# A change to a kernel

A Trainium2 kernel in raw Bass. Each change is traced through the code before it is run; then its result is given, and at the end why.

## The inputs

The reference program's inputs, by name, type and shape:

~~~text
L0_attn_x: float32 [8, 512, 128]
L0_attn_W_in: float32 [128, 1056]
L0_attn_A_log: float32 [32]
L0_attn_dt_bias: float32 [32]
L0_attn_B_norm_bias: float32 [1, 64]
L0_attn_C_norm_bias: float32 [1, 64]
L0_attn_W_out: float32 [256, 128]
L0_ffn_W_r: float32 [128, 128]
L0_ffn_W_k: float32 [128, 128]
L0_ffn_W_v: float32 [128, 128]
L0_ffn_mu_r: float32 [128]
L0_ffn_mu_k: float32 [128]
~~~

## The kernel

This version passes the check below. Parts that the changes do not touch are left out, as marked.

~~~python
from contextlib import ExitStack
import numpy as np
import concourse.bass as bass
from concourse import mybir
F32 = mybir.dt.float32
F32R = mybir.dt.float32r
I32 = mybir.dt.int32
ALU = mybir.AluOpType
ACT = mybir.ActivationFunctionType
AX_X = mybir.AxisListType.X
B, T, D = 8, 512, 128
L = 64
NC_ = T // L
NQ = B // 2
NT = NC_ * NQ
H, P, R, N = 32, 8, 2, 64
DI = H * P
G3 = R + 1
O_BC, O_Z, O_X, O_S = 0, G3 * N, G3 * N + DI, G3 * N + DI + DI * R
NS = 3 * H
# ... lines 21 to 24 left out
SCALE2_INV = float(N * R)
MAGIC = 1.5 * 2.0 ** 23
TWO_PI_HI = 6.28125
TWO_PI_LO = float(2 * np.pi - 6.28125)
# ... lines 29 to 58 stand in the diff
    with ctx:
        def sb(name, *shape, dt=F32):
            return ctx.enter_context(nc.sbuf_tensor(name, list(shape), dt))
        def sem(name):
            return ctx.enter_context(nc.semaphore(name))
        def at(buf, i):
            if isinstance(i, int):
                return buf[:, i, :]
            return buf[:, bass.ds(i, 1), :].rearrange("p a n -> p (a n)")
        def wait_past(eng, semaphore, value):
            if not isinstance(value, int) or value > 0:
                eng.wait_ge(semaphore, value)
        def steps(eng, n, body, first=1):
            for k in range(first):
                body(k)
            with eng.Fori(first, n) as k:
                body(k)
# ... lines 76 to 88 left out
        bcb_sb = sb("bcb_sb", 128, G3 * N)
# ... lines 90 to 92 left out
        dt_all = sb("dt_all", 128, NT, H)
        g_all = sb("g_all", 128, NT, H)
        b_all = sb("b_all", 128, NT, H)
        bnext = sb("bnext", 128, NT, H)
        la_all = sb("la_all", 128, NT, H)
# ... lines 98 to 104 stand in the diff
        csq_all = sb("csq_all", 128, NT, 1)
        tokc = sb("tokc", 128, 8, NT)
        halfn = sb("halfn", 128, 8)
        epst = sb("epst", 128, 4)
        one = sb("one", 128, 1)
        def ps(n):
            return ctx.enter_context(nc.psum_tensor(f"bank{n}", [128, 512], F32))
        bank = [ps(n) for n in range(3)]
        scores = ctx.enter_context(nc.psum_tensor("scores", [128, R, 512], F32))
        bank += [scores[:, r, :] for r in range(R)] + [ps(n) for n in range(5, 8)]
        def c_(name):
            return cm[:, CONSTS.index(name), :]
# ... lines 117 to 133 left out
        v2, s2, p2, g2 = (sem("tables_" + n) for n in ("vector", "scalar", "tensor", "pool"))
# ... lines 135 to 139 left out
                .rearrange("p (t h) -> p t h", h=H)
        pre3 = scratch(0)
# ... lines 142 to 147 stand in the diff
            return buf[:].rearrange("p t h -> p (t h)")
        x_hi = sb("x_hi", 128, 2, 128, dt=F32R)
        x_lo = sb("x_lo", 128, 2, 128, dt=F32R)
# ... lines 151 to 192 stand in the diff
        fnb = sb("fnb", 128, 2 * NQ)
        mean_o = sb("mean_o", 128, NQ)
# ... lines 195 to 208 left out
        C = {n: sem("c_" + n) for n in cnames}
# ... lines 210 to 262 left out
        def _(pool):
# ... lines 264 to 282 left out
            def lower_part(n, par):
                pool.wait_ge(S["x_hi"], n + 1)
                if not isinstance(n, int) or n >= 2:
                    pool.wait_ge(S["x_ps"], n - 1)
                    pool.wait_ge(S["zbc_ps"], n - 1)
                nc.gpsimd.tensor_tensor(x_lo[:, par], at(xnT_all, n), x_hi[:, par].bitcast(F32),
                                        ALU.subtract).then_inc(S["x_lo"], 1)
# ... lines 290 to 296 left out
            for j in range(2):
                t = slice(16 * j, 16 * j + 16)
                pool.wait_ge(g2, 1 + j)
                nc.gpsimd.tensor_tensor(b_all[:, t], dt_all[:, t], g_all[:, t], ALU.subtract).then_inc(g2, 1)
# ... lines 301 to 335 stand in the diff
                nc.gpsimd.tensor_tensor(st[:, q].rearrange("p (h e) -> p h e", e=P),
# ... lines 337 to 385 stand in the diff
            with pool.If(fl > 0):
# ... lines 387 to 396 left out
                nc.gpsimd.tensor_tensor(x_all[:, rows], o_all[:, rows], x_all[:, rows], ALU.add).then_inc(C["x1"], 1)
# ... lines 398 to 418 left out
        def _(act):
            act.wait_ge(s_a, 32)
            nc.scalar.activation(negA[:], negA[:], ACT.Exp).then_inc(s2, 1)
            def copy_in(n, par):
                if not isinstance(n, int) or n >= 2:
                    act.wait_ge(S["x_ps"], n - 1)
                    act.wait_ge(S["zbc_ps"], n - 1)
                    act.wait_ge(S["x_lo"], n - 1)
                nc.scalar.activation(x_hi[:, par], at(xnT_all, n), ACT.Copy).then_inc(S["x_hi"], 1)
# ... lines 428 to 463 left out
            for j in range(2):
                act.wait_ge(p2, P_CUM[j])
                nc.scalar.activation(ec_all[:, 16 * j:16 * j + 16].rearrange("p t h -> p (t h)"), bank[4 + j][:],
                                     ACT.Exp, scale=flag[:, 0:1]).then_inc(s2, 1)
                nc.scalar.activation(eg_all[:, 16 * j:16 * j + 16].rearrange("p t h -> p (t h)"), bank[4 + j][:],
                                     ACT.Exp, scale=flag[:, 1:2]).then_inc(s2, 1)
            act.wait_ge(g2, B_AT)
# ... lines 471 to 482 stand in the diff
                t = slice(16 * j, 16 * j + 16)
                act.wait_ge(v2, ANG_AT[j])
                for slot in slots:
                    src, scale, bias = ((turns, -1.0, halfpi[:, 0:1]), (ang_in, -1.0, 0.0), (ang_in, 1.0, 0.0),
# ... lines 487 to 490 left out
            def squares(n, par):
# ... lines 492 to 495 left out
                for r in range(R):
                    cols = slice(2 * r * N, (2 * r + 1) * N)
                    nc.scalar.activation(junk[:, cols], bank[0][:, cols], ACT.Square,
# ... lines 499 to 526 stand in the diff
                nc.scalar.activation(yt[:].rearrange("p k m -> p (k m)"), bank[6][:, 0:DI], ACT.Copy).then_inc(S["yt_sb"], 1)
            def late_ysq(i, par):
                act.wait_ge(S["ysq_done"], i)
                act.wait_ge(S["y_ready"], i + 1)
                nc.scalar.activation(junk_y[:], y[:, par], ACT.Square, scale=float(DI) ** -0.5,
                                     accum_out=at(ysq_all, i)).then_inc(S["ysq_done"], 1)
# ... lines 533 to 569 stand in the diff
                    wait_past(act, C["tr_ps"], k)
                nc.scalar.activation(xn2[:, q], at(x_all, k * NQ + q), ACT.Identity, scale=frs[:, q:q + 1],
# ... lines 572 to 577 stand in the diff
            late_ysq(NT - 1, (NT - 1) % 2)
            late_o(NT - 1)
            def chunk(k, par):
                if has(k, 1):
                    act.wait_ge(C["r_ps"], k)
                    wait_past(act, C["f"], (k - 1) * NQ)
                    nc.scalar.activation(th[:].rearrange("p q d -> p (q d)"), bank[2][:], ACT.Tanh,
                                         scale=0.5).then_inc(C["th"], 1)
# ... lines 586 to 613 left out
        def _(pe):
            pe.wait_ge(s_c, 16)
            pe.wait_ge(s_w, 16)
            def first_phase(k):
# ... lines 618 to 621 left out
                        mm = nc.tensor.transpose(bank[j][:, (t % 4) * 128:(t % 4) * 128 + 128], xn8[:, t], c_("ident"))
                    mm.then_inc(a_tr, 1)
                for j in range(2):
# ... lines 625 to 627 left out
                    for t in range(4 * j, 4 * j + 4):
                        mm = nc.tensor.matmul(bank[2 + j][:, (t % 4) * NS:(t % 4) * NS + NS], xt8[:, t], w_sb[:, O_S:],
# ... lines 630 to 633 left out
            def project_bc(n, par):
                pe.wait_ge(S["x_hi"], n + 1)
                pe.wait_ge(S["x_lo"], n + 1)
                pe.wait_ge(S["z_silu"], n)
                for k, (a, b) in enumerate(parts):
                    mm = nc.tensor.matmul(bank[0][:, 0:O_X], a[:, par], b[:, 0:O_X], start=(k == 0), stop=(k == 2))
                mm.then_inc(S["zbc_ps"], 1)
# ... lines 641 to 647 stand in the diff
            pe.wait_ge(s_split, 2)
            pe.wait_ge(a_ev, 2 * NT // AK)
            project_x(0, 0)
            project_bc(0, 0)
            pe.wait_ge(s_c2, 16)
            lf = la_all[:].rearrange("p t h -> p (t h)")
            E = NQ * H
            for j in range(2):
                pe.wait_ge(v2, LA_AT - 1 + j)
                nc.tensor.matmul(bank[4 + j][:], c_("centre"), lf[:, 512 * j:512 * j + 512], start=True,
                                 stop=True).then_inc(p2, 1)
# ... lines 659 to 671 stand in the diff
                nc.tensor.matmul(bank[6 + j][:], c_("tri"), mt[:, 512 * j:512 * j + 512], start=True, stop=False)
                pe.wait_ge(v2, PRE_AT - NC_ // 2 * (1 - j))
# ... lines 674 to 728 stand in the diff
                    nc.tensor.matmul(scores[:, 1, 0:1], c_("ident"), one[:], start=True, stop=True)
                def token(t):
# ... lines 731 to 747 stand in the diff
                for k in range(2):
                    mm = nc.tensor.transpose(bank[6][:, k * 128:k * 128 + 128], y[:, par, k * 128:k * 128 + 128],
                                             c_("ident"))
                mm.then_inc(S["yt_ps"], 1)
            def y_out(i):
                pe.wait_ge(S["yt_sb"], i + 1)
# ... lines 754 to 787 stand in the diff
            pe.wait_ge(s2, F_AT)
# ... lines 789 to 793 left out
            def chunk(k, par):
# ... lines 795 to 798 left out
                        mm = nc.tensor.transpose(bank[0][:, q * 128:q * 128 + 128], xn2[:, q], c_("ident"))
# ... lines 800 to 827 left out
        def _(dve):
# ... lines 829 to 932 left out
            cols_of = lambda j: slice(512 * j, 512 * j + 512)
            whole_turns(0)
            low_turns(0)
# ... lines 936 to 1021 stand in the diff
                    vec.tensor_tensor(sk[:].rearrange("p (h e) -> p h e", e=P), st[:, q].rearrange("p (h e) -> p h e", e=P),
                                      fk[:].unsqueeze(2).broadcast_to([128, H, P]), ALU.mult).then_inc(G["s1"], 1)
                    dve.wait_ge(G["y_ps"], n + 1)
# ... lines 1025 to 1030 left out
                    vec.tensor_tensor(st[:, q], bank[5][:, 0:DI], sk[:], ALU.add).then_inc(G["st"], 1)
                steps(dve, L, token, first=1 if isinstance(i, int) and i == 0 else 0)
                dve.wait_ge(G["yk"], (i + 1) * L)
            def stats(i):
                vec.bn_stats(at(ost_all, i), at(o_all, i)).then_inc(S["ost_done"], 1)
# ... lines 1036 to 1062 left out
            def norm_bias(k):
                dve.wait_ge(C["pow"], k + 1)
# ... lines 1065 to 1133 stand in the diff
            with dve.If(fl > 0):
# ... lines 1135 to 1137 left out
            def chunk(k, par):
# ... lines 1139 to 1187 left out
    bb, cb = np.asarray(L0_attn_B_norm_bias).reshape(-1), np.asarray(L0_attn_C_norm_bias).reshape(-1)
# ... lines 1189 to 1208 left out
~~~

## The check

Each version is built for the chip and then run in the instruction-level simulator with its race detector on. The run must end, and the outputs must be finite and agree with the reference within bounds. A version can fail by a data race, a semaphore race, a deadlock, NaN or inf, wrong values, a read of memory that it has not written, or a refusal by the build. The simulator fills memory that was never written with NaN and refuses most reads of bytes that still belong to an earlier tile.

## Change 1, to the kernel above

~~~diff
--- before.py
+++ after.py
@@ -29,30 +29,29 @@
 PI_IN = 3.1415925
 MOM = 6
 FLAG_AT = 6
-S_A, S_LN, S_CUM, F_AT, TABLES_AT = 1, 3, 7, 12, 21
+S_A, S_LN, S_CUM, F_AT, TABLES_AT = 1, 3, 7, 10, 19
 MIN_AT, SIG_AT, CLIP_AT, LA_AT, DTSUM_AT, MT_AT, PRE_AT = 2, 3, 5, 7, 8, 9, 17
-ANG_AT, EG_AT = (23, 30), 27
+ANG_AT = (23, 29)
 G_AT, B_AT, WSUM_AT = 2, 5, 6
-P_CUM, P_LATE, P_EARLY, P_ANG = (1, 2), (3, 6), (4, 7), (5, 8)
+P_CUM, P_DECAY, P_ANG = (1, 2), (3, 5), (4, 6)
 FAC_POW = MOM + 3
-CONSTS = ["ident", "strict", "tri", "ones", "centre", "late", "early", "shift", "edge", "hot"]
+CONSTS = ["ident", "masks", "tri", "ones", "centre", "other", "late", "early", "hot"]
 def constants():
     k, m = np.arange(128)[:, None], np.arange(128)[None, :]
     same, kl, ml = k // L == m // L, k % L, m % L
     mid = L // 2 - 1
     mats = {
         "ident": k == m,
-        "strict": kl < ml,
+        "masks": np.where(m < L, kl < ml, kl == ml),
         "tri": same & (kl <= ml),
         "ones": same,
-        "late": same & (kl > mid),
-        "early": same & (kl <= mid),
-        "shift": same & (kl == ml + 1),
-        "edge": same & (kl == 0) & (ml == L - 1),
+        "other": ~same,
+        "late": ~same & (kl > mid),
+        "early": ~same & (kl <= mid),
         "hot": (kl == m) & (m < L),
     }
     mats = {n: v.astype(np.float32) for n, v in mats.items()}
-    mats["centre"] = mats["tri"] - mats["early"]
+    mats["centre"] = mats["tri"] - (same & (kl <= mid)).astype(np.float32)
     return np.concatenate([mats[n] for n in CONSTS], axis=1).astype(np.float32)
 def build(nc, x, w_in, a_log, dt_bias, bc_bias, w_out, w_r, w_k, w_v, mu, consts, out, force_general=False):
     ctx = ExitStack()
@@ -98,7 +97,7 @@
         ec_all = sb("ec_all", 128, NT, H)
         eg_all = sb("eg_all", 128, NT, H)
         f_all = sb("f_all", 128, NT, H)
-        r_all = sb("r_all", 128, NT, H)
+        w2_all = sb("w2_all", 128, NT, 2, H)
         cs_all = sb("cs_all", 128, NT, 4 * H)
         ost_all = sb("ost_all", 128, NT, 6)
         ysq_all = sb("ysq_all", 128, NT, 1)
@@ -142,6 +141,14 @@
         turns = scratch(1)
         ang = scratch(2)
         ang_in = scratch(3)
+        def within(n):
+            return not isinstance(n, int) or 0 <= n < NT
+        def w2_of(n):
+            if isinstance(n, int):
+                return w2_all[:, n].rearrange("p a h -> p (a h)")
+            return w2_all[:, bass.ds(n, 1)].rearrange("p t a h -> p (t a h)")
+        def half(h):
+            return slice(64 * h, 64 * h + 64)
         def carries(i):
             return not isinstance(i, int) or i < NT - NQ
         def flat(buf):
@@ -151,42 +158,34 @@
         w_hi = sb("w_hi", 128, O_S, dt=F32R)
         w_lo = sb("w_lo", 128, O_S, dt=F32R)
         s_split = sem("w_split")
-        bc = sb("bc", 128, 2, G3 * N)
+        bc = sb("bc", 128, G3 * N)
         rot = sb("rot", 128, G3, 2, 2, H)
-        turned_bc = sb("turned_bc", 128, 2, G3, N)
-        xs = sb("xs", 128, 2, DI * R)
-        zs = sb("zs", 128, 2, DI)
+        turned_bc = sb("turned_bc", 128, NQ, G3, N)
+        zs = sb("zs", 128, NQ, DI)
         junk = sb("junk", 128, G3 * N)
         junk_y = sb("junk_y", 128, DI)
         msb = sb("msb", 128, 2, R)
         mse = sb("mse", 128, R)
         rb = sb("rb", 128, 2, R)
-        wx = sb("wx", 128, 2, H, R)
+        wx = sb("wx", 128, 2, 2, H * R)
         x1 = sb("x1", 128, 2, DI * R)
-        prod = sb("prod", 128, R, N)
-        cb = sb("cb", 128, R)
-        cbr = sb("cbr", 128, 2, R)
-        d0 = sb("d0", 128, DI)
-        d1 = sb("d1", 128, DI)
-        dg = sb("dg", 128, 2, DI)
-        bt = sb("bt", 128, 2, 128)
-        sg = sb("sg", 128, R, L)
+        xg = sb("xg", 128, 2, DI * R)
+        bt = sb("bt", 128, 2, 2, 128)
+        sg = sb("sg", 128, 2, R, L)
         st = sb("st", 128, NQ, DI)
         sp = sb("sp", 128, DI)
-        ya = sb("ya", 128, DI)
-        ys = sb("ys", 128, DI)
         y = sb("y", 128, 2, DI)
         yt = sb("yt", 128, 2, 128)
-        oh = sb("oh", 128, 2, 128)
-        xk = sb("xk", 128, 2, DI * R)
+        oh = sb("oh", 128, 128)
+        xk = sb("xk", 128, DI * R)
         fk = sb("fk", 128, H)
         sk = sb("sk", 128, DI)
         yk = sb("yk", 128, DI)
         names = ("x_hi x_lo zbc_ps x_ps bc_ready rotated bc_turned x_silu z_silu sq_done mse_ready rb_ready w_ready "
-                 "x1_ready prod_ready cb_ready cbr_ready d0_ready d1_ready dg_ready t_ps t_sb sg_ps sg_ready p_ps "
-                 "p_added st_ready st_scaled y_ps ya_ready ys_ready y_ready ysq_done yt_ps yt_sb o_ps o_sb ost_done st_zero").split()
+                 "zec_ready x1_ready xg_ready t_ps t_sb sg_ps sg_ready p_ps p_added st_ready y_ps y_ready ysq_done "
+                 "yt_ps yt_sb o_ps o_sb ost_done st_zero weights").split()
         S = {n: sem(n) for n in names}
-        G = {n: sem("g_" + n) for n in ("oh x1k fk_ps fk_sb s1 y_ps yk p_ps st zero done".split())}
+        G = {n: sem("g_" + n) for n in ("oh x1k fk_ps fk_sb s1 y_ps yk p_ps st zero own".split())}
         fst = sb("fst", 128, 2 * NQ, 6)
         fmo = sb("fmo", 128, 6, 2 * NQ)
         frs = sb("frs", 128, 2 * NQ)
@@ -301,35 +300,25 @@
             pool.wait_ge(s_bn, 4 * 16)
             nc.gpsimd.tensor_tensor(bnext[:], bnext[:], g_all[:], ALU.add).then_inc(g2, 1)
             def early(n, par):
-                pool.wait_ge(S["bc_ready"], n + 1)
-                pool.wait_ge(S["cb_ready"], n)
-                nc.gpsimd.tensor_tensor(prod[:], bc[:, par].rearrange("p (g n) -> p g n", g=G3)[:, 0:G3:2],
-                                        bc[:, par, N:2 * N].unsqueeze(1).broadcast_to([128, R, N]),
-                                        ALU.mult).then_inc(S["prod_ready"], 1)
                 pool.wait_ge(S["sq_done"], n + 1)
                 nc.gpsimd.tensor_tensor(mse[:], msb[:, par], epst[:, 0:R], ALU.add).then_inc(S["mse_ready"], 1)
                 pool.wait_ge(S["mse_ready"], n + 1)
                 nc.gpsimd.tensor_tensor(rb[:, par], mse[:], halfn[:, 0:R], ALU.pow).then_inc(S["rb_ready"], 1)
                 pool.wait_ge(S["rb_ready"], n + 1)
                 if not isinstance(n, int) or n >= 2:
-                    pool.wait_ge(S["x1_ready"], n - 1)
+                    pool.wait_ge(S["xg_ready"], n - 1)
                 if isinstance(n, int) and n == 0:
-                    pool.wait_ge(v2, EG_AT)
-                nc.gpsimd.tensor_tensor(wx[:, par], at(eg_all, n).unsqueeze(2).broadcast_to([128, H, R]),
-                                        rb[:, par].unsqueeze(1).broadcast_to([128, H, R]),
+                    pool.wait_ge(S["weights"], 2)
+                nc.gpsimd.tensor_tensor(wx[:, par].rearrange("p a (h r) -> p (a h) r", r=R),
+                                        w2_of(n).unsqueeze(2).broadcast_to([128, 2 * H, R]),
+                                        rb[:, par].unsqueeze(1).broadcast_to([128, 2 * H, R]),
                                         ALU.mult).then_inc(S["w_ready"], 1)
-                pool.wait_ge(S["cb_ready"], n + 1)
-                if not isinstance(n, int) or n >= 2:
-                    pool.wait_ge(S["d1_ready"], n - 1)
-                nc.gpsimd.tensor_tensor(cbr[:, par], cb[:], rb[:, par], ALU.mult).then_inc(S["cbr_ready"], 1)
-            def own_weight(n, par):
-                pool.wait_ge(S["d1_ready"], n + 1)
-                if not isinstance(n, int) or n >= 2:
-                    pool.wait_ge(S["ys_ready"], n - 1)
-                nc.gpsimd.tensor_tensor(dg[:, par].rearrange("p (h e) -> p h e", e=P),
-                                        d1[:].rearrange("p (h e) -> p h e", e=P),
-                                        at(g_all, n).unsqueeze(2).broadcast_to([128, H, P]),
-                                        ALU.mult).then_inc(S["dg_ready"], 1)
+            def decayed_z(n, q):
+                pool.wait_ge(S["z_silu"], n + 1)
+                nc.gpsimd.tensor_tensor(zs[:, q].rearrange("p (h e) -> p h e", e=P),
+                                        zs[:, q].rearrange("p (h e) -> p h e", e=P),
+                                        at(ec_all, n).unsqueeze(2).broadcast_to([128, H, P]),
+                                        ALU.mult).then_inc(S["zec_ready"], 1)
             def state(i, q):
                 pool.wait_ge(S["p_added"], i + 1)
                 pool.wait_ge(S["y_ps"], i + 1)
@@ -337,49 +326,36 @@
                                         sp[:].rearrange("p (h e) -> p h e", e=P),
                                         at(f_all, i).unsqueeze(2).broadcast_to([128, H, P]),
                                         ALU.mult).then_inc(S["st_ready"], 1)
-            def gated(i, par):
-                pool.wait_ge(S["ys_ready"], i + 1)
-                pool.wait_ge(S["z_silu"], i + 1)
-                if not isinstance(i, int) or i >= 2:
-                    pool.wait_ge(S["yt_ps"], i - 1)
-                    pool.wait_ge(S["ysq_done"], i - 1)
-                nc.gpsimd.tensor_tensor(y[:, par], ys[:], zs[:, par], ALU.mult).then_inc(S["y_ready"], 1)
             def factors(c):
                 cols = slice(c * 2 * NQ, (c + 1) * 2 * NQ)
                 nc.gpsimd.tensor_tensor(tokc[:, 7, cols], tokc[:, 6, cols], halfn[:, 0:2 * NQ],
                                         ALU.pow).then_inc(fac_p, 1)
-            def step(i, q, general, ahead=3, chunk=None):
-                par, other = q % 2, (q + 1) % 2
-                last = ahead < 1
-                if not last:
-                    early(i + 1, other)
-                if ahead >= 3:
-                    lower_part(i + 3, other)
-                if not general and carries(i):
-                    state(i, q)
-                if chunk is not None and chunk < NC_ // 2 - 1:
+            def step(n, q, general):
+                if within(n + 3) and not (isinstance(n, int) and n + 3 < 2):
+                    lower_part(n + 3, (q + 3) % 2)
+                if within(n + 2):
+                    early(n + 2, q % 2)
+                    decayed_z(n + 2, (q + 2) % NQ)
+                if not general and within(n) and carries(n):
+                    state(n, q)
+                if isinstance(n, int) and 0 <= n - (NT - NQ) < NC_ // 2 - 1:
                     pool.wait_ge(fac_v, FAC_POW)
-                    factors(chunk)
-                if not last:
-                    own_weight(i + 1, other)
-                if last:
+                    factors(n - (NT - NQ))
+                if isinstance(n, int) and n == NT - 1:
                     pool.wait_ge(C["mom"], MOM)
                     rstd2(0)
-                gated(i, par)
             def rstd2(k):
                 wait_past(pool, C["normed"], k * NQ)
                 nc.gpsimd.tensor_tensor(frs[:, 0:NQ], fmo[:, 5, 0:NQ], halfn[:, 0:NQ], ALU.pow).then_inc(C["pow"], 1)
             def tiles(general):
-                early(0, 0)
-                lower_part(2, 0)
-                own_weight(0, 0)
-                for q in range(NQ):
-                    step(q, q, general)
+                for n in range(-2, NQ):
+                    step(n, n % NQ, general)
+                pool.wait_ge(S["weights"], 4)
                 with pool.Fori(1, NC_ - 1) as c:
                     for q in range(NQ):
                         step(c * NQ + q, q, general)
-                for q in range(NQ):
-                    step((NC_ - 1) * NQ + q, q, general, ahead=min(3, NQ - 1 - q), chunk=q)
+                for n in range(NT - NQ, NT):
+                    step(n, n % NQ, general)
             pool.wait_ge(prep, FLAG_AT)
             pool.wait_ge(s2, F_AT)
             fl = pool.value_load(flag_i[0:1, 0:1], min_val=0, max_val=1)
@@ -471,12 +447,8 @@
             act.wait_ge(v2, DTSUM_AT)
             nc.scalar.activation(dt_all[:], la_all[:], ACT.Exp).then_inc(s2, 1)
             for j in range(2):
-                w = 512 if j == 0 else 512 - NQ * H
-                act.wait_ge(p2, P_LATE[j])
+                act.wait_ge(p2, P_DECAY[j])
                 nc.scalar.activation(flat(f_all)[:, 512 * j:512 * j + 512], bank[2 + j][:], ACT.Exp).then_inc(s2, 1)
-                act.wait_ge(p2, P_EARLY[j])
-                nc.scalar.activation(flat(r_all)[:, 512 * j:512 * j + w], bank[4 + j][:, 0:w],
-                                     ACT.Exp).then_inc(s2, 1)
             act.wait_ge(s_warm, 1)
             nc.scalar.activation(halfpi[:, 1:2], halfpi[:, 0:1], ACT.Silu).then_inc(s2, 1)
             def cos_sin(j, slots=range(4)):
@@ -499,28 +471,18 @@
                                          scale=float(N) ** -0.5, accum_out=msb[:, par, r:r + 1])
                 nc.scalar.activation(junk[:, N:2 * N], bank[0][:, N:2 * N], ACT.Square, scale=float(N) ** -0.5,
                                      accum_out=at(csq_all, n)).then_inc(S["sq_done"], 1)
-            def x_gate(n, par):
+            def x_gate(n):
                 act.wait_ge(S["x_ps"], n + 1)
-                if not isinstance(n, int) or n >= 2:
-                    act.wait_ge(S["x1_ready"], n - 1)
-                    act.wait_ge(S["d1_ready"], n - 1)
-                nc.scalar.activation(xs[:, par], bank[1][:], ACT.Silu).then_inc(S["x_silu"], 1)
-            def z_gate(n, par):
+                nc.scalar.activation(bank[1][:], bank[1][:], ACT.Silu).then_inc(S["x_silu"], 1)
+            def z_gate(n, q):
                 act.wait_ge(S["zbc_ps"], n + 1)
-                if not isinstance(n, int) or n >= 2:
-                    act.wait_ge(S["y_ready"], n - 1)
-                nc.scalar.activation(zs[:, par], bank[0][:, O_Z:O_Z + DI], ACT.Silu).then_inc(S["z_silu"], 1)
-            def turned(n):
+                if not isinstance(n, int) or n >= NQ:
+                    act.wait_ge(S["y_ready"], n - NQ + 1)
+                nc.scalar.activation(zs[:, q], bank[0][:, O_Z:O_Z + DI], ACT.Silu).then_inc(S["z_silu"], 1)
+            def turned(n, par):
                 act.wait_ge(S["t_ps"], n + 1)
-                nc.scalar.activation(bt[:].rearrange("p g m -> p (g m)"), bank[2][:, 0:2 * 128],
+                nc.scalar.activation(bt[:, par].rearrange("p g m -> p (g m)"), bank[2][:, 0:2 * 128],
                                      ACT.Copy).then_inc(S["t_sb"], 1)
-            def own_token(n, par):
-                act.wait_ge(S["x_silu"], n + 1)
-                act.wait_ge(S["cbr_ready"], n + 1)
-                act.wait_ge(S["d1_ready"], n)
-                nc.scalar.activation(d0[:].rearrange("p (h e) -> p h e", e=P),
-                                     xs[:, par].rearrange("p (h r e) -> p r h e", r=R, e=P)[:, 0],
-                                     ACT.Copy, scale=cbr[:, par, 0:1]).then_inc(S["d0_ready"], 1)
             def late_yt(i):
                 act.wait_ge(S["yt_ps"], i + 1)
                 act.wait_ge(S["o_ps"], i)
@@ -533,37 +495,31 @@
             def late_o(i):
                 act.wait_ge(S["o_ps"], i + 1)
                 nc.scalar.activation(at(o_all, i), bank[6][:, DI:DI + D], ACT.Copy).then_inc(S["o_sb"], 1)
-            def step(i, q, ahead=3, behind=True):
-                par, other = q % 2, (q + 1) % 2
-                if ahead >= 1:
-                    x_gate(i + 1, other)
-                    squares(i + 1, other)
-                    z_gate(i + 1, other)
-                if ahead >= 3:
-                    copy_in(i + 3, other)
-                if behind:
-                    late_yt(i - 1)
-                if ahead >= 1:
-                    turned(i + 1)
-                    own_token(i + 1, other)
-                if behind:
-                    late_ysq(i - 1, other)
-                    late_o(i - 1)
+            def step(n, q):
+                if within(n - 2):
+                    late_o(n - 2)
+                if within(n + 1):
+                    x_gate(n + 1)
+                    turned(n + 1, (q + 1) % 2)
+                if within(n + 3) and not (isinstance(n, int) and n + 3 < 2):
+                    copy_in(n + 3, (q + 3) % 2)
+                if within(n - 1):
+                    late_yt(n - 1)
+                if within(n + 2):
+                    squares(n + 2, q % 2)
+                    z_gate(n + 2, (q + 2) % NQ)
+                if within(n - 1):
+                    late_ysq(n - 1, (q + 1) % 2)
             act.wait_ge(S["st_zero"], 2)
-            x_gate(0, 0)
-            squares(0, 0)
-            z_gate(0, 0)
-            copy_in(2, 0)
-            turned(0)
-            own_token(0, 0)
-            for q in range(NQ):
-                step(q, q, behind=q > 0)
-                cos_sin(1, [q])
+            for n in range(-2, NQ):
+                step(n, n % NQ)
+                if n >= 0:
+                    cos_sin(1, [n])
             with act.Fori(1, NC_ - 1) as c:
                 for q in range(NQ):
                     step(c * NQ + q, q)
-            for q in range(NQ):
-                step((NC_ - 1) * NQ + q, q, ahead=min(3, NQ - 1 - q))
+            for n in range(NT - NQ, NT):
+                step(n, n % NQ)
             def normed(k, q):
                 if q == 0:
                     act.wait_ge(C["norm_bias"], k + 1)
@@ -572,6 +528,7 @@
                                      bias=fnb[:, q:q + 1]).then_inc(C["normed"], 1)
             for q in range(NQ // 2):
                 normed(0, q)
+            late_o(NT - 2)
             late_yt(NT - 1)
             for q in range(NQ // 2, NQ):
                 normed(0, q)
@@ -641,7 +598,7 @@
             def project_x(n, par):
                 pe.wait_ge(S["x_hi"], n + 1)
                 pe.wait_ge(S["x_lo"], n + 1)
-                pe.wait_ge(S["x_silu"], n)
+                pe.wait_ge(S["xg_ready"], n)
                 for k, (a, b) in enumerate(parts):
                     mm = nc.tensor.matmul(bank[1][:], a[:, par], b[:, O_X:O_S], start=(k == 0), stop=(k == 2))
                 mm.then_inc(S["x_ps"], 1)
@@ -659,13 +616,10 @@
             pe.wait_ge(a_sm, 4 * NT // AK)
             pe.wait_ge(a_dt, 2 * NT // AK)
             mt, pre = flat(th_all), flat(pre3)
-            def decay_after(j):
-                nc.tensor.matmul(bank[2 + j][:], c_("late"), lf[:, 512 * j:512 * j + 512], start=True,
-                                 stop=True).then_inc(p2, 1)
-            def decay_next(j):
+            def decay_to_next(j):
                 w = 512 if j == 0 else 512 - E
-                pe.wait_ge(s2, S_CUM - 2 + 2 * j)
-                nc.tensor.matmul(bank[4 + j][:, 0:w], c_("early"), lf[:, 512 * j + E:512 * j + E + w], start=True,
+                nc.tensor.matmul(bank[2 + j][:], c_("late"), lf[:, 512 * j:512 * j + 512], start=True, stop=False)
+                nc.tensor.matmul(bank[2 + j][:, 0:w], c_("early"), lf[:, 512 * j + E:512 * j + E + w], start=False,
                                  stop=True).then_inc(p2, 1)
             def angle_sums(j):
                 pe.wait_ge(v2, MT_AT)
@@ -674,55 +628,61 @@
                 nc.tensor.matmul(bank[6 + j][:], c_("ones"), pre[:, 512 * j:512 * j + 512], start=False,
                                  stop=True).then_inc(p2, 1)
             for j in range(2):
-                decay_after(j)
-                decay_next(j)
+                decay_to_next(j)
                 angle_sums(j)
-            def turn(n, par):
+            def turn(n, q):
                 pe.wait_ge(S["bc_turned"], n + 1)
                 pe.wait_ge(S["t_sb"], n)
                 for k in range(2):
                     mm = nc.tensor.transpose(bank[2][:, 128 * k:128 * k + 128],
-                                             turned_bc[:, par, k:k + 2].rearrange("p g n -> p (g n)"), c_("ident"))
+                                             turned_bc[:, q, k:k + 2].rearrange("p g n -> p (g n)"), c_("ident"))
                 mm.then_inc(S["t_ps"], 1)
-            def half(h):
-                return slice(64 * h, 64 * h + 64)
-            def score(n):
+            def score(n, par):
                 pe.wait_ge(S["t_sb"], n + 1)
                 pe.wait_ge(S["sg_ready"], n)
                 for r in range(R):
                     for h in range(2):
-                        mm = nc.tensor.matmul(scores[half(h), r, 0:L], bt[half(r), r, half(h)], bt[half(r), 1 - r, half(h)],
-                                              start=True, stop=True)
+                        mm = nc.tensor.matmul(scores[half(h), r, 0:L], bt[half(r), par, r, half(h)],
+                                              bt[half(r), par, 1 - r, half(h)], start=True, stop=True)
                 mm.then_inc(S["sg_ps"], 1)
-            def new_state(par, x):
-                for r in range(R):
-                    for h in range(2):
-                        mm = nc.tensor.matmul(bank[5][half(h), 0:DI], turned_bc[half(h), par, 2 * r], rx(x, r)[half(h)],
-                                              start=(r == 0), stop=(r == R - 1))
+            def rx(buf, r):
+                return buf.rearrange("p (h r e) -> p r h e", r=R, e=P)[:, r]
+            def new_state(r, q, x):
+                for h in range(2):
+                    mm = nc.tensor.matmul(bank[5][half(1 - h), 0:DI], turned_bc[half(h), q, 2 * r], rx(x, r)[half(h)],
+                                          start=(r == 0), stop=(r == R - 1))
                 return mm
-            def from_state(state, stop):
+            def from_state(par, state, stop):
                 for h in range(2):
-                    mm = nc.tensor.matmul(bank[7][half(h), 0:DI], bt[half(h), 1 - h, half(h)], state[half(h)], start=True,
+                    mm = nc.tensor.matmul(bank[7][half(h), 0:DI], bt[half(1 - h), par, h, half(h)], state[half(1 - h)],
+                                          start=True, stop=stop)
+                return mm
+            def within_chunk(a, r, x, start, stop):
+                for h in range(2):
+                    mm = nc.tensor.matmul(bank[7][half(h), 0:DI], sg[half(h), a, r], rx(x, r)[half(h)], start=start,
                                           stop=stop)
                 return mm
-            def rx(buf, r):
-                return buf.rearrange("p (h r e) -> p r h e", r=R, e=P)[:, r]
-            def mix(i, q, par):
-                pe.wait_ge(S["x1_ready"], i + 1)
-                if carries(i):
-                    pe.wait_ge(S["p_added"], i)
-                    new_state(par, x1[:, par]).then_inc(S["p_ps"], 1)
-                if not isinstance(i, int) or i >= NQ:
-                    pe.wait_ge(S["st_scaled"], i - NQ + 1)
+            def inter(n, q, par):
+                if n >= NQ:
+                    pe.wait_ge(S["st_ready"], n - NQ + 1)
                 else:
                     pe.wait_ge(S["st_zero"], 2)
-                pe.wait_ge(S["ya_ready"], i)
-                from_state(st[:, q], stop=False)
-                pe.wait_ge(S["sg_ready"], i + 1)
+                pe.wait_ge(S["t_sb"], n + 1)
+                pe.wait_ge(S["y_ready"], n)
+                from_state(par, st[:, q], stop=False)
+            def mix(n, q, par):
+                pe.wait_ge(S["x1_ready"], n + 1)
+                pe.wait_ge(S["p_added"], min(n, NT - NQ))
+                pe.wait_ge(S["sg_ready"], n + 1)
                 for r in range(R):
-                    for h in range(2):
-                        mm = nc.tensor.matmul(bank[7][half(h), 0:DI], sg[half(h), r], rx(x1[:, par], r)[half(h)],
-                                              start=False, stop=(r == R - 1))
+                    if carries(n):
+                        mm = new_state(r, q, x1[:, par])
+                        if r == R - 1:
+                            mm.then_inc(S["p_ps"], 1)
+                    within_chunk(0, r, x1[:, par], start=False, stop=False)
+                pe.wait_ge(S["xg_ready"], n + 1)
+                for r in range(R):
+                    mm = within_chunk(1, r, xg[:, par], start=False, stop=(r == R - 1))
                 mm.then_inc(S["y_ps"], 1)
             def mix_general(i, q, par):
                 def gate():
@@ -731,17 +691,28 @@
                     n = i * L + t
                     pe.wait_ge(G["oh"], n + 1)
                     wait_past(pe, G["fk_sb"], n)
-                    nc.tensor.matmul(bank[3][:, 0:H], oh[:, 0], at(dt_all, i), start=True, stop=True).then_inc(G["fk_ps"], 1)
-                    pe.wait_ge(S["t_sb"], i + 1)
+                    wait_past(pe, G["st"], n)
+                    nc.tensor.matmul(bank[5][:, DI:DI + H], oh[:], at(dt_all, i), start=True, stop=True)\
+                        .then_inc(G["fk_ps"], 1)
                     pe.wait_ge(G["s1"], n + 1)
                     wait_past(pe, G["yk"], n)
                     gate()
-                    from_state(sk[:], stop=True).then_inc(G["y_ps"], 1)
+                    from_state(par, sk[:], stop=True).then_inc(G["y_ps"], 1)
                     pe.wait_ge(G["x1k"], n + 1)
                     wait_past(pe, G["st"], n)
                     gate()
-                    new_state(par, xk[:, 0]).then_inc(G["p_ps"], 1)
-                steps(pe, L, token, first=1 if isinstance(i, int) and i == 0 else 0)
+                    for r in range(R):
+                        mm = new_state(r, q, xk[:])
+                    mm.then_inc(G["p_ps"], 1)
+                pe.wait_ge(S["sg_ready"], i + 1)
+                pe.wait_ge(S["x1_ready"], i + 1)
+                pe.wait_ge(S["xg_ready"], i + 1)
+                pe.wait_ge(S["y_ready"], i)
+                steps(pe, L, token, first=1 if i == 0 else 0)
+                pe.wait_ge(G["yk"], (i + 1) * L)
+                for r in range(R):
+                    mm = within_chunk(1, r, xg[:, par], start=(r == 0), stop=(r == R - 1))
+                mm.then_inc(S["y_ps"], 1)
             def y_turn(i, par):
                 pe.wait_ge(S["y_ready"], i + 1)
                 pe.wait_ge(S["o_sb"], i)
@@ -754,34 +725,27 @@
                 for k in range(2):
                     mm = nc.tensor.matmul(bank[6][:, DI:DI + D], yt[:, k], wo_sb[:, k], start=(k == 0), stop=(k == 1))
                 mm.then_inc(S["o_ps"], 1)
-            def step(i, q, general, first=False, ahead=2):
-                par, other = q % 2, (q + 1) % 2
-                last = ahead < 1
-                if not last:
-                    project_bc(i + 1, other)
-                if general:
-                    mix_general(i, q, par)
-                else:
-                    mix(i, q, par)
-                if not first:
-                    y_turn(i - 1, other)
-                if not last:
-                    turn(i + 1, other)
-                if ahead >= 2:
-                    project_x(i + 2, par)
-                if not first:
-                    y_out(i - 1)
-                if not last and not general:
-                    score(i + 1)
+            def step(n, general):
+                q, par, other = n % NQ, n % 2, (n + 1) % 2
+                if 0 < n + 1 < NT:
+                    project_x(n + 1, other)
+                if n + 1 < NT:
+                    turn(n + 1, (n + 1) % NQ)
+                if n + 2 < NT:
+                    project_bc(n + 2, par)
+                if within(n) and not general:
+                    inter(n, q, par)
+                if within(n - 1):
+                    y_turn(n - 1, other)
+                if within(n):
+                    (mix_general if general else mix)(n, q, par)
+                if n + 1 < NT:
+                    score(n + 1, other)
+                if within(n - 1):
+                    y_out(n - 1)
             def tiles(general):
-                turn(0, 0)
-                project_x(1, 1)
-                if not general:
-                    score(0)
-                for i in range(NT):
-                    step(i, i % NQ, general, first=(i == 0), ahead=min(2, NT - 1 - i))
-                y_turn(NT - 1, (NT - 1) % 2)
-                y_out(NT - 1)
+                for n in range(-1, NT + 1):
+                    step(n, general)
             pe.wait_ge(s_w2, 16 * 6)
             pe.wait_ge(s_split, 2)
             pe.wait_ge(prep, FLAG_AT)
@@ -936,86 +900,64 @@
             sine_angles(0)
             cosine_angles(0)
             chain[0] = ANG_AT[0]
-            def token_weights():
+            def token_weights(j):
+                t = tiles_of(j)
                 dve.wait_ge(s2, S_CUM)
                 dve.wait_ge(g2, WSUM_AT)
-                vec.tensor_tensor(eg_all[:], bnext[:], eg_all[:], ALU.mult).then_inc(v2, 1)
-            def biased(n, par):
+                vec.tensor_tensor(w2_all[:, t, 0], bnext[:, t], eg_all[:, t], ALU.mult).then_inc(S["weights"], 1)
+                vec.tensor_tensor(w2_all[:, t, 1], g_all[:, t], eg_all[:, t], ALU.mult).then_inc(S["weights"], 1)
+            def biased(n):
                 dve.wait_ge(S["zbc_ps"], n + 1)
-                if not isinstance(n, int) or n >= 2:
-                    dve.wait_ge(S["prod_ready"], n - 1)
-                vec.tensor_tensor(bc[:, par], bank[0][:, 0:G3 * N], bcb_sb[:], ALU.mult).then_inc(S["bc_ready"], 1)
-            def rotations(n, par, general):
+                vec.tensor_tensor(bc[:], bank[0][:, 0:G3 * N], bcb_sb[:], ALU.mult).then_inc(S["bc_ready"], 1)
+            def rotations(n, q):
                 dve.wait_ge(S["bc_ready"], n + 1)
-                vec.tensor_tensor(rot[:], bc[:, par].rearrange("p (g a n) -> p g a n", g=G3, a=2).unsqueeze(3)
+                vec.tensor_tensor(rot[:], bc[:].rearrange("p (g a n) -> p g a n", g=G3, a=2).unsqueeze(3)
                                   .broadcast_to([128, G3, 2, 2, H]),
                                   at(cs_all, n).rearrange("p (a j n) -> p a j n", a=2, j=2).unsqueeze(1)
                                   .broadcast_to([128, G3, 2, 2, H]), ALU.mult).then_inc(S["rotated"], 1)
-                dve.wait_ge(S["prod_ready"], n + 1)
-                vec.tensor_reduce(cb[:], prod[:], AX_X, ALU.add).then_inc(S["cb_ready"], 1)
                 dve.wait_ge(S["rotated"], n + 1)
-                if not isinstance(n, int) or n >= 2:
-                    if general:
-                        dve.wait_ge(G["p_ps"], (n - 1) * L)
-                    else:
-                        dve.wait_ge(S["y_ps"], n - 1)
-                vec.tensor_tensor(turned_bc[:, par].rearrange("p g (j n) -> p g j n", j=2), rot[:, :, 0], rot[:, :, 1],
+                vec.tensor_tensor(turned_bc[:, q].rearrange("p g (j n) -> p g j n", j=2), rot[:, :, 0], rot[:, :, 1],
                                   ALU.add).then_inc(S["bc_turned"], 1)
-            def weighted_x(n, par):
-                dve.wait_ge(S["x_silu"], n + 1)
-                dve.wait_ge(S["w_ready"], n + 1)
-                vec.tensor_tensor(x1[:, par].rearrange("p (a e) -> p a e", e=P),
-                                  xs[:, par].rearrange("p (a e) -> p a e", e=P),
-                                  wx[:, par].rearrange("p h r -> p (h r)").unsqueeze(2).broadcast_to([128, H * R, P]),
-                                  ALU.mult).then_inc(S["x1_ready"], 1)
-            def own_token(n, par):
-                dve.wait_ge(S["d0_ready"], n + 1)
-                dve.wait_ge(S["dg_ready"], n)
-                vec.scalar_tensor_tensor(out=d1[:].rearrange("p (h e) -> p h e", e=P),
-                                         in0=xs[:, par].rearrange("p (h r e) -> p r h e", r=R, e=P)[:, 1],
-                                         scalar=cbr[:, par, 1:2], in1=d0[:].rearrange("p (h e) -> p h e", e=P),
-                                         op0=ALU.mult, op1=ALU.add).then_inc(S["d1_ready"], 1)
+            def weighted_x(n, par, a):
+                if a == 0:
+                    dve.wait_ge(S["x_silu"], n + 1)
+                    dve.wait_ge(S["w_ready"], n + 1)
+                vec.tensor_tensor((x1, xg)[a][:, par].rearrange("p (a e) -> p a e", e=P),
+                                  bank[1][:].rearrange("p (a e) -> p a e", e=P),
+                                  wx[:, par, a].unsqueeze(2).broadcast_to([128, H * R, P]),
+                                  ALU.mult).then_inc(S[("x1_ready", "xg_ready")[a]], 1)
             def mask(n):
                 dve.wait_ge(S["sg_ps"], n + 1)
-                vec.tensor_tensor(sg[:], scores[:, :, 0:L], c_("strict")[:, 0:L].unsqueeze(1).broadcast_to([128, R, L]),
-                                  ALU.mult)\
-                    .then_inc(S["sg_ready"], 1)
+                vec.tensor_tensor(sg[:], scores[:, :, 0:L].unsqueeze(1).broadcast_to([128, 2, R, L]),
+                                  c_("masks").rearrange("p (a m) -> p a m", a=2).unsqueeze(2)
+                                  .broadcast_to([128, 2, R, L]), ALU.mult).then_inc(S["sg_ready"], 1)
             def state(i, q):
                 dve.wait_ge(S["p_ps"], i + 1)
                 dve.wait_ge(S["st_ready"], i)
-                if not isinstance(i, int) or i >= NQ:
-                    dve.wait_ge(S["st_scaled"], i - NQ + 1)
                 vec.tensor_tensor(sp[:], bank[5][:, 0:DI], st[:, q], ALU.add).then_inc(S["p_added"], 1)
-            def rescale(i, q):
-                dve.wait_ge(S["st_ready"], i + 1)
-                vec.tensor_tensor(st[:, q].rearrange("p (h e) -> p h e", e=P), st[:, q].rearrange("p (h e) -> p h e", e=P),
-                                  at(r_all, i).unsqueeze(2).broadcast_to([128, H, P]), ALU.mult)\
-                    .then_inc(S["st_scaled"], 1)
-            def scaled_y(i):
-                dve.wait_ge(S["y_ps"], i + 1)
-                vec.tensor_tensor(ya[:].rearrange("p (h e) -> p h e", e=P),
-                                  bank[7][:, 0:DI].rearrange("p (h e) -> p h e", e=P),
-                                  at(ec_all, i).unsqueeze(2).broadcast_to([128, H, P]), ALU.mult)\
-                    .then_inc(S["ya_ready"], 1)
-            def summed_y(i, par, general):
-                if not general:
-                    dve.wait_ge(S["ya_ready"], i + 1)
-                dve.wait_ge(S["dg_ready"], i + 1)
-                dve.wait_ge(S["y_ready"], i)
-                vec.tensor_tensor(ys[:], (yk if general else ya)[:], dg[:, par], ALU.add).then_inc(S["ys_ready"], 1)
+            def gated(n, q, par, general):
+                dve.wait_ge(S["y_ps"], n + 1)
+                dve.wait_ge(S["zec_ready"], n + 1)
+                if not isinstance(n, int) or n >= 2:
+                    dve.wait_ge(S["yt_ps"], n - 1)
+                    dve.wait_ge(S["ysq_done"], n - 1)
+                if general:
+                    vec.tensor_tensor(yk[:], bank[7][:, 0:DI], yk[:], ALU.add).then_inc(G["own"], 1)
+                    dve.wait_ge(G["own"], n + 1)
+                vec.tensor_tensor(y[:, par], yk[:] if general else bank[7][:, 0:DI], zs[:, q],
+                                  ALU.mult).then_inc(S["y_ready"], 1)
             def tokens_general(i, q, par):
-                dve.wait_ge(S["ys_ready"], i)
                 dve.wait_ge(S["x1_ready"], i + 1)
                 vec.memset(yk[:], 0.0).then_inc(G["zero"], 1)
                 def token(t):
                     n = i * L + t
                     hot = cm[:, CONSTS.index("hot"), bass.ds(t, 1) if not isinstance(t, int) else slice(t, t + 1)]
                     wait_past(dve, G["fk_ps"], n)
-                    vec.tensor_scalar(oh[:, 0], c_("ones"), hot, None, ALU.mult).then_inc(G["oh"], 1)
+                    vec.tensor_scalar(oh[:], c_("other"), hot, None, ALU.mult).then_inc(G["oh"], 1)
                     wait_past(dve, G["p_ps"], n)
-                    vec.tensor_scalar(xk[:, 0], x1[:, par], hot, None, ALU.mult).then_inc(G["x1k"], 1)
+                    vec.tensor_scalar(xk[:], x1[:, par], hot, None, ALU.mult).then_inc(G["x1k"], 1)
                     dve.wait_ge(G["fk_ps"], n + 1)
-                    vec.tensor_copy(fk[:], bank[3][:, 0:H]).then_inc(G["fk_sb"], 1)
+                    vec.tensor_copy(fk[:], bank[5][:, DI:DI + H]).then_inc(G["fk_sb"], 1)
                     dve.wait_ge(G["fk_sb"], n + 1)
                     wait_past(dve, G["st"], n)
                     wait_past(dve, G["y_ps"], n)
@@ -1065,69 +1007,62 @@
                 wait_past(dve, C["normed"], k * NQ)
                 vec.scalar_tensor_tensor(out=fnb[:, 0:NQ], in0=fmo[:, 0, 0:NQ], scalar=-0.5, in1=frs[:, 0:NQ],
                                          op0=ALU.mult, op1=ALU.mult).then_inc(C["norm_bias"], 1)
-            def step(i, q, general, first=False, last=False):
-                par, other = q % 2, (q + 1) % 2
-                if general:
-                    tokens_general(i, q, par)
-                if not first:
-                    dve.wait_ge(S["o_sb"], i - 1)
-                if not last:
-                    biased(i + 1, other)
-                if not first:
-                    stats(i - 2)
-                if not last:
-                    rotations(i + 1, other, general)
-                if not general and carries(i):
-                    state(i, q)
-                if not general and (not isinstance(i, int) or 0 < i <= NT - NQ):
-                    rescale(i - 1, (q - 1) % NQ)
-                if isinstance(i, int) and i == NT - NQ:
+            def step(n, q, general):
+                if within(n - 1):
+                    if general:
+                        tokens_general(n - 1, (q - 1) % NQ, (q + 1) % 2)
+                    elif carries(n - 1):
+                        state(n - 1, (q - 1) % NQ)
+                    gated(n - 1, (q - 1) % NQ, (q + 1) % 2, general)
+                if within(n):
+                    mask(n)
+                if within(n - 3):
+                    dve.wait_ge(S["o_sb"], n - 2)
+                    stats(n - 3)
+                if isinstance(n, int) and n == NT - NQ:
                     dve.wait_ge(S["ost_done"], NT - 2 * NQ)
                     dve.wait_ge(S["ysq_done"], NT - 2 * NQ)
                     factor_terms(slice(0, NT - 2 * NQ), 0)
-                if isinstance(i, int) and i == NT - 3:
+                if isinstance(n, int) and n == NT - 3:
                     residual(0)
-                if isinstance(i, int) and i == NT - 2:
+                if isinstance(n, int) and n == NT - 2:
                     dve.wait_ge(C["x1_first"], 1)
                     stats2(0)
-                if last:
+                if isinstance(n, int) and n == NT - 1:
                     dve.wait_ge(C["stats"], NQ)
                     moments(dve, fst, fmo, NQ, C["mom"], 0, EPS_LN)
-                if not last:
-                    weighted_x(i + 1, other)
-                if not general:
-                    scaled_y(i)
-                if not last:
-                    own_token(i + 1, other)
-                summed_y(i, par, general)
-                if not last and not general:
-                    mask(i + 1)
-                if last:
+                if isinstance(n, int) and n == NT:
                     norm_bias(0)
                     residual(1)
                     dve.wait_ge(C["x1_first"], 2)
                     stats2(1)
-            biased(0, 0)
+                if within(n + 1):
+                    weighted_x(n + 1, (q + 1) % 2, 0)
+                if within(n + 2) and not (isinstance(n, int) and n == -2):
+                    biased(n + 2)
+                if within(n + 1):
+                    weighted_x(n + 1, (q + 1) % 2, 1)
+                if within(n + 2):
+                    rotations(n + 2, (q + 2) % NQ)
+            biased(0)
             whole_turns(1)
             def tiles(general):
                 dve.wait_ge(s2, TABLES_AT - 4)
-                rotations(0, 0, general)
-                token_weights()
-                weighted_x(0, 0)
+                step(-2, NQ - 2, general)
+                token_weights(0)
                 low_turns(1)
-                own_token(0, 0)
                 sine_angles(1)
-                if not general:
-                    mask(0)
                 cosine_angles(1)
-                for q in range(NQ):
-                    step(q, q, general, first=(q < 2))
+                step(-1, NQ - 1, general)
+                token_weights(1)
+                for n in range(NQ):
+                    step(n, n, general)
                 dve.wait_ge(s2, TABLES_AT)
                 with dve.Fori(1, NC_ - 1) as c:
                     for q in range(NQ):
                         step(c * NQ + q, q, general)
-                for q in range(NQ):
-                    step((NC_ - 1) * NQ + q, q, general, last=(q == NQ - 1))
+                for n in range(NT - NQ, NT + 1):
+                    step(n, n % NQ, general)
             dve.wait_ge(s_w2, 16 * 6)
             dve.wait_ge(S["st_zero"], 2)
             fl = dve.value_load(flag_i[0:1, 0:1], min_val=0, max_val=1)
~~~

### Trace

**Step 1. The diff, in its order.**
- Constants: F_AT 12→10, TABLES_AT 21→19, ANG_AT[1] 30→29; EG_AT goes; P_DECAY=(3,5), P_ANG=(4,6). `CONSTS` gets "masks" and "other"; late/early become `~same`.
- Buffers: `r_all`→`w2_all`; `xs`, `prod`, `cb`, `cbr`, `d0`, `d1`, `dg`, `ya`, `ys` go; `bc` becomes single; `turned_bc` and `zs` get NQ=4 slots; `bt` and `wx` grow; `xg` is new; `sg` holds two masks.
- Pool: `early` shortened, `decayed_z` new, `gated` moved to DVE.
- ACT: `x_gate` works in place in bank 1; new step order.
- PE: decay accumulates in banks 2/3; state halves are flipped; `inter`, `mix`, `mix_general` and `step` are new.
- DVE: `token_weights(j)`, two `weighted_x`, `mask` into two planes, `gated`, new step.

**Step 2. Do the counts agree?** s2: S_CUM=7, `dt_all` 8, two f activations 9 and 10 (F_AT), Silu 11, four tables 15 (TABLES_AT-4), four more 19. p2: centre 1, 2; decay0 3; angle0 4; decay1 5; angle1 6. v2 loses only the old `eg_all` increment, so 30 becomes 29. The bodies of `low_turns` and its relatives, and any definition of `tiles_of`, are left out; those counts close as far as printed.

**Step 3. Is the flipped state arithmetic right?** bt k=0 holds group 0 (B0) in partitions 0–63 and group 1 (C) in 64–127; k=1 holds C below and B1 above. `from_state` h=0 takes `bt[half(1), par, 0]`, which is C; h=1 takes `bt[half(0), par, 1]`, also C. `new_state` writes half(1-h), so `st[half(1-h)]` belongs to sequence h. Its factor must come from the other half's tokens: `~same` does that. f is exp(late of this tile + early of tile+NQ). With E=128, j=0 reads columns 128–640 and j=1 reads 640–1024 into w=384. The last four tiles are not covered, but `carries` excludes them. The state is thus moved from midpoint to midpoint, matching `eg` and `ec`, so `rescale` is no longer needed.

**Step 4. Is the own-token term kept?** The second half of "masks" is kl==ml, so `sg[:,1]` carries the rotated diagonal B·C. The same rotation on both leaves the product unchanged. `xg` carries g·eg·rb, and `zs` carries ec; ec·eg is 1 on the diagonal. The value agrees with the old `dg`.

**Step 5. Operands.** `weighted_x` has one PSUM input, bank 1 as 64×8, and wx[:, par, a] of 64 values broadcast to 8. `mask` has one PSUM input. Pool touches only SBUF. Matmul operands share partitions: `turned_bc[half(h)]` with `rx(x, r)[half(h)]`; `bt[half(1 - h)]` with `state[half(1 - h)]`. Additions come to about 14 KB per partition and removals slightly more, so space is not in question.

**Step 6. PSUM accumulation.** Bank 7: `from_state` starts each half, then `within_chunk(0,…)` and `(1,…)` add with start=False. The halves lie in different quadrants, so the starts do not clear one another, as the Trainium skill's PSUM page states. `new_state` interleaves in bank 5, another bank. In bank 3 the early matmul adds only to columns whose bits the late one set.
Does a row-tile clash arise? `from_state` h=0 has rows 64–127 and writes bank 7 quadrants 0–1; `within_chunk` h=0 has rows 0–63 and writes the same quadrants. The PSUM page says different row tiles may not write one bank × quadrant at the same time. For n≥1 the full-array `y_turn` lies between. For n=0 `new_state` h=1 occupies rows 64–127 between them, after a `x1_ready`/`sg_ready` wait. The semaphores do not strictly exclude overlap there; a residual risk remains.

**Step 7. Buffer reuse, middle trip n=10.**
- Bank 1: `project_x(11)` waits `xg_ready` 11, the second read of tile 10.
- Bank 0: `project_bc(12)` waits `z_silu` 12 and follows `turn(11)`, which waited `bc_turned` 12, hence after `biased(11)`.
- `turned_bc`: rotations(12) overwrites tile 8; `gated(9)` waited `y_ps` 10.
- `x1`/`xg`: writing tile 11 overwrites 9, closed by the same wait.
- `zs`: z_gate(12) waits `y_ready` 9, so gated(8) is over.
- `wx`: early(12) waits `xg_ready` 11.
- `sg`: mask(10) follows gated(9)'s `y_ps` 10.
- `bt`: turned(11) overwrites tile 9; turn(11) follows inter(9) and score(9) on PE, whose matmuls complete in program order.
- `st`: Pool writes after `p_added` and `y_ps`; inter(10) waits `st_ready` 7, which is state(6).
- Bank 7: inter(10) waits `y_ready` 10. `bc` and `yk` stay on DVE behind `rotated` and `own`.

**Step 8. Startup.** DVE step(-2) does rotations(0) only; PE step -1 does turn(0), project_bc(1) after `z_silu` 1, score(0). ACT step -2 does squares(0), z_gate(0); step -1 does x_gate(0), turned(0,0), copy_in(2,0), squares(1), z_gate(1). Pool step -2 waits `weights` 2, given by `token_weights(0)` after rotations(0), which needs nothing from Pool's steps. Tiles up to 5 use the first half of `w2_all`; `weights` 4 comes before the Fori. Bank 2 is rewritten by turn(0) after rotations(0), which waited s2≥15, past the f reads.

**Step 9. Is there a cycle in steady state?** For PE step n, `bc_turned` n+2 and `x1_ready` n+1 come from DVE step n-1; `z_silu` n+2 and `x_hi` n+3 from ACT step n-1; `o_sb` n-1 from the first ACT item of step n, needing y_out(n-2) of PE step n-1. DVE step n starts with `p_ps` n and `y_ps` n from PE step n-1, and `zec_ready` n from Pool step n-3. Its biased(n+2) needs project_bc(n+2), issued before inter(n). ACT's late_yt(n-1) needs y_turn(n-1), which needs `y_ready` n only. Pool's state(n) needs DVE step n+1, which needs w_ready n+2 from Pool step n, issued before state(n). No cycle.

**Step 10. Tail.** The Fori ends at n=27, so n+3=30. `p_added` stops at 28; `min(n, 28)` matches. At n=28 stats(25) gives 26≥24. DVE 31 gives `mom`, Pool 31 gives `pow`, DVE 32 runs gated(31), stats(29), norm_bias(0). ACT's normed(0) waits on that, then late_o(30) releases y_turn(31) in PE step 32. Stats of 30 and 31 stay in left-out code, as the old last step also ended at stats(29).

**Step 11. General branch.** `gate` writes scores[:, 1, 0:1]; `mix_general` waits `sg_ready` i+1 first, so mask(i) has read them, and score(i+1) rewrites. `fk` in bank 5 columns 256–287 waits `G["st"]` and `fk_sb`; the later `new_state` follows `s1`, after the copy. `other` selects the flipped half.

**Step 12. Weighing.** No printed line fails. The riskiest new access is the in-place Silu in bank 1, shared by PE, ACT and DVE; `pe.wait_ge(S["xg_ready"], n)` closes it. The n=0 row-tile pair and unseen helpers leave some doubt. The forecast is a pass.

Verdict before the run: it passes the check (chance of passing: 77 in 100).

### Result

The version failed with a data race.

~~~text
PsumBankConflict: PSUM bank conflict (core 0): PE WRITE(bank7) and the earlier PE WRITE(bank7) both use PSUM bank 7, partitions 0-31, and nothing orders them: the earlier instruction is PE instruction #98 and engine PE is only synchronized with PE instructions through #89. PSUM collision: two Tensor Engine matmuls from different row tiles (stationary operands at SBUF partitions 64 and 0, tiling mode 64x64) write the same PSUM bank quadrant (partitions 0-63 and 0-63) without ordering. The PE array runs different row tiles of one tiling mode concurrently; on trn2 this is NRT error 1004 (PSUM_COLLISION) at 4 or more fp32 columns per matmul and silently wrong sums at 1-2 columns.
Prior Instruction I-1834 :  PE Matmult wait:S[y_ready]>=0 out=[dt.float32@bank7_set:[[512, 64], [1, 256]]] in=[dt.float32@st_set+65536:[[1024, 64], [1, 256]], dt.float32@bt_set+32768:[[512, 64], [1, 64]]] start_tensor_calc=True stop_tensor_calc=False tile_size=(64, 64) tile_position=(64, 0) 
Current Instruction I-1841 :  PE Matmult out=[dt.float32@bank7_set:[[512, 64], [1, 256]]] in=[dt.float32@x1_set:[[1024, 64], [16, 32], [1, 8]], dt.float32@sg_set:[[256, 64], [1, 64]]] start_tensor_calc=False stop_tensor_calc=False tile_size=(64, 64) tile_position=(0, 0) 
~~~

## Trying a fix

Step 6 found this pair: #98 is `from_state` h=0 (I-1834, `tile_position=(64, 0)`), I-1841 is `within_chunk` h=0 at (0, 0), both for n=0. PE is synchronized only through #89. The repair needs a completion wait on `from_state`; the general branch already has one through `G["yk"]`.

~~~diff
--- before.py
+++ after.py
@@ -184,5 +184,5 @@
         names = ("x_hi x_lo zbc_ps x_ps bc_ready rotated bc_turned x_silu z_silu sq_done mse_ready rb_ready w_ready "
                  "zec_ready x1_ready xg_ready t_ps t_sb sg_ps sg_ready p_ps p_added st_ready y_ps y_ready ysq_done "
-                 "yt_ps yt_sb o_ps o_sb ost_done st_zero weights").split()
+                 "yt_ps yt_sb o_ps o_sb ost_done st_zero weights from_st").split()
         S = {n: sem(n) for n in names}
         G = {n: sem("g_" + n) for n in ("oh x1k fk_ps fk_sb s1 y_ps yk p_ps st zero own".split())}
@@ -670,8 +670,9 @@
                 pe.wait_ge(S["t_sb"], n + 1)
                 pe.wait_ge(S["y_ready"], n)
-                from_state(par, st[:, q], stop=False)
+                from_state(par, st[:, q], stop=False).then_inc(S["from_st"], 1)
             def mix(n, q, par):
                 pe.wait_ge(S["x1_ready"], n + 1)
                 pe.wait_ge(S["p_added"], min(n, NT - NQ))
+                pe.wait_ge(S["from_st"], n + 1)
                 pe.wait_ge(S["sg_ready"], n + 1)
                 for r in range(R):
~~~

`from_state` returns its h=1 matmul, which completes after h=0, so `from_st` at n + 1 covers both halves before any `within_chunk` of that tile. `inter(n)` always precedes `mix(n)` on PE, so no deadlock arises. The next `from_state` is ordered by `y_ready`. Banks 3, 4 and 5 keep one row tile per quadrant. More semaphores went than came. A second fault hidden until now is the remaining risk. Chance of passing: 82 in 100.

The patched version passed the check.

The pass bears out the missing completion wait and shows no second fault; the patched version was not run on a chip. The patch cures the fault. Its wait also holds the first `new_state`, which writes bank 5 and does not need it; directly before the first `within_chunk` would keep that overlap. "Banks 3, 4 and 5 keep one row tile" is false in the general branch: `oh[:]` and `gate` also bring full-array writes to banks 5 and 4.

## Why change 1 failed

The deciding rule is on the Trainium skill's PSUM page: matmuls from different row tiles of one tiling mode may not write one bank × quadrant at once, and software must order them.

In the passing kernel `from_state` and the `sg[half(h), r]` matmuls of `mix` both used `half(h)` for operands and output: one row tile per half of bank 7, ordered by the queue.

The skill page measured error 1004 for such overlapping writes, so the kernel can fail on a chip; whether this pair would overlap, with `new_state` between, is not run.

The trace in hindsight. Step 6 named the exact pair and asked the right question, then left it as a small risk on timing. It even wrote "The semaphores do not strictly exclude overlap there", yet step 12 says "No printed line fails". The assumption was that intervening matmuls count as ordering. The printed code shows otherwise: the `from_state` in `inter` carried no increment, and neither `x1_ready` nor `sg_ready` for tile 0 comes from an instruction that waits for it. That made it a certain finding, not a "residual risk". The mirrored pair, h=1 on partitions 64–127, was not named. For n≥1 the printed waits do not cover `from_state` either; the message is about n=0 and does not show whether the full-array `y_turn` between is order enough.

Step 7 is also loose: `own` orders the add before the multiply, not the multiply's read of `yk` before the next tile's `memset`. That is on DVE in the general branch and does not touch the reported pair. The patched version leaves it as it was and passes, so no failure from it is shown.

Step 9 has two slips that do not touch the fault. `y_turn(n-1)` waits `o_sb` n-1 as well as `y_ready` n, and `w_ready` n+2 comes from `early(n+1)` in Pool step n-1, not step n.

To carry over. When a change moves a matmul's operands to other partitions while its accumulation group stays in one bank × quadrant, compare the row tiles of all writers of the same tiling mode there; where they differ, look for a semaphore wait, direct or through other engines, that implies the earlier matmul's completion, or an explicit drain, not merely for work issued between.
